# A change to a kernel

A Trainium2 kernel in raw Bass. Each change is traced through the code before it is run; then its result is given, and at the end why.

## The inputs

From the reference program:

~~~python
kernel_name = 'mk_gnn_resnorm_d4_gnn_r64_4beec7'
~~~

The reference program's inputs, by name, type and shape:

~~~text
x: float32 [100000, 64]
src: int32 [50000]
dst: int32 [50000]
edge_attr_32: float32 [50000, 32]
L0_gnn_ws0: float32 [64, 128]
L0_gnn_wn0: float32 [64, 128]
L0_gnn_b0: float32 [128]
L0_gnn_ws1: float32 [128, 128]
L0_gnn_wn1: float32 [128, 128]
L0_gnn_b1: float32 [128]
L0_gnn_ws2: float32 [128, 64]
L0_gnn_wn2: float32 [128, 64]
L0_gnn_b2: float32 [64]
L1_gnn_W1: float32 [64, 64]
L1_gnn_b1: float32 [64]
L1_gnn_W2: float32 [64, 64]
L1_gnn_b2: float32 [64]
L2_gnn_W1: float32 [64, 64]
L2_gnn_b1: float32 [64]
L2_gnn_W2: float32 [64, 64]
L2_gnn_b2: float32 [64]
L3_gnn_mW1: float32 [160, 128]
L3_gnn_mb1: float32 [128]
L3_gnn_mW2: float32 [128, 64]
L3_gnn_mb2: float32 [64]
L3_gnn_uW1: float32 [128, 128]
L3_gnn_ub1: float32 [128]
L3_gnn_uW2: float32 [128, 64]
L3_gnn_ub2: float32 [64]
~~~

## The kernel

This version passes the check below. Parts that the changes do not touch are left out, as marked.

~~~python
import concourse.bass as bass
from concourse import mybir
from contextlib import ExitStack
F32, BF16, I32, U8 = mybir.dt.float32, mybir.dt.bfloat16, mybir.dt.int32, mybir.dt.uint8
ALU = mybir.AluOpType
ACT = mybir.ActivationFunctionType
AX = mybir.AxisListType
P = 128
NT = 16
BN = P * NT
GT = 8
ET = 8
HT = 4
D = 64
H = 128
DE = 32
EPS = 1e-5
RB = 8
RING = RB * ET
IX = 4 * ET
SKEWS = 4
STEP = P // SKEWS
class Sizes:
    def __init__(self, nodes, edges):
# ... lines 25 to 32 left out
        self.rows = self.nb * BN
        assert nodes < self.rows - BN
        self.pad_node = (self.nb - 1) * BN
        self.wide = -(-(self.tiles + NT) // P) * P
def build(nc, z, a, out):
    ctx = ExitStack()
    NB = z.nb
    EB = z.eb
    def sb(name, shape, dt=F32):
# ... lines 42 to 51 stand in the diff
        if name in POOL_DMAS:
            key = kept(name)
            if key not in soft:
                soft[key] = ctx.enter_context(nc.semaphore(key))
            return soft[key]
        if name not in names:
            names[name] = sets[current[0]][len(names)]
        return names[name]
    def since(name):
        return base.get(kept(name), 0) if name in POOL_DMAS else first[0]
    def carry(name, count):
        base[kept(name)] = since(name) + count
# ... lines 64 to 71 left out
    def start_at_one(sp, semaphores):
        for s in semaphores:
            sp.sem_clear(s)
            sp.sem_inc(s, 1)
    def now(uses):
        return uses + (1 + first[0])
    def before(uses):
        return uses + first[0]
    def landed(name, uses, dmas=1):
        return uses * (16 * dmas) + (16 * dmas + since(name))
# ... lines 82 to 124 left out
    HOT = NT * P
    RING_D, RING_H = SKEWS * RING * (D + 1), RING * H
    arena = sb("arena", [P, RING_D + 2 * HOT])
# ... lines 128 to 142 left out
    ix_now = sb("ix_now", [P, 2 * IX], I32)
    ix_dst = sb("ix_dst", [P, 2 * IX], I32)
    def setup():
        pro = ExitStack()
        def tb(name, shape, dt=F32):
            return pro.enter_context(nc.sbuf_tensor(name, shape, dt))
# ... lines 149 to 151 left out
        def part(n, dt=I32):
# ... lines 153 to 165 left out
        sc = part(12 * 32, F32)[0:32, :].rearrange("p (k n) -> p k n", k=12)
        sc_i = part(8 * 32)[0:32, :].rearrange("p (k n) -> p k n", k=8)
# ... lines 168 to 171 left out
        skew = tb("skew", [P, z.wide // P], I32)
# ... lines 173 to 180 left out
        NW = z.wide // P
        with nc.Block() as block:
            n_loads = [0]
            @block.sync
            def _(sp):
# ... lines 186 to 232 left out
                for at in range(0, left, NT):
                    n = min(NT, left - at)
                    for table in (win_d, skew_d):
                        sp.dma_start(table[z.tiles + at:z.tiles + at + n].rearrange("(o n) -> o n", o=1), zero_i[:, 0:n]).then_inc(S("tabs2"), 16)
# ... lines 237 to 239 left out
                with nc.allow_non_contiguous_dma(reason="a table of a few hundred numbers, once"):
                    sp.dma_start(kw[:, :], win_d.rearrange("(c p) -> p c", p=P)).then_inc(S("tabs4"), 16)
                    sp.dma_start(skew[:, :], skew_d.rearrange("(c p) -> p c", p=P)).then_inc(S("tabs4"), 16)
# ... lines 243 to 246 left out
            def _(pool):
# ... lines 248 to 257 left out
                pool.iota(sc_i[:, 0, :], pattern=[[1, 32]], base=0, channel_multiplier=32).then_inc(S("iotas"), 1)
                pool.iota(tid_i[:, :], pattern=[[P, NW]], base=0, channel_multiplier=1).then_inc(S("iotas"), 1)
                pool.wait_ge(S("tabs4"), 32)
                pool.wait_ge(S("kw2"), 1)
                for c in range(NW):
                    if c >= 2:
                        pool.wait_ge(S("winf"), c - 1)
# ... lines 265 to 271 stand in the diff
                def step(ins):
                    k[0] += 1
                    ins.then_inc(S("chain"), 1)
                    ve.wait_ge(S("chain"), k[0])
                V = nc.vector
                for w in (wg1, wg2, wi1, wi2, wm1e, wm2, wu2):
                    last = V.memset(w[:, :], 0.0)
                last.then_inc(S("zeroed"), 1)
# ... lines 280 to 301 left out
                ve.sem_inc(S("listed"), 1)
# ... lines 303 to 318 left out
                C, INC, EXC, ENDS, A, B, CC, DD = range(8)
                step(V.tensor_copy(sc[:, C, :], ps[0][0:32, 0:32]))
                step(V.tensor_tensor_scan(sc[:, INC, :], ones[0:32, :], sc[:, C, :], 0.0, ALU.mult, ALU.add))
                V.tensor_copy(sc[:, 10, 0:1], sc[:, INC, 31:32]).then_inc(S("tot"), 1)
# ... lines 323 to 325 left out
                step(V.tensor_tensor(sc[:, EXC, :], sc[:, ENDS, :], sc[:, C, :], ALU.subtract))
                step(V.tensor_copy(sc_i[:, 1, :], sc[:, EXC, :]))
                step(V.tensor_scalar(sc_i[:, 3, :], sc_i[:, 1, :], 7, None, ALU.logical_shift_right))
                step(V.tensor_copy(sc[:, A, :], sc_i[:, 3, :]))
                step(V.tensor_scalar(sc_i[:, 2, :], sc_i[:, 1, :], 5, None, ALU.logical_shift_right))
                step(V.tensor_copy(sc[:, 8, :], sc_i[:, 2, :]))
                step(V.tensor_scalar(sc[:, B, :], sc[:, 8, :], float(STEP), float(P), ALU.mult, ALU.add))
                step(V.tensor_tensor(sc[:, B, :], sc[:, ENDS, :], sc[:, B, :], ALU.is_gt))
# ... lines 334 to 343 stand in the diff
                step(V.tensor_scalar(sc[:, CC, :], sc[:, 11, :], float(z.tiles - NT), None, ALU.is_lt))
                step(V.tensor_tensor(sc[:, B, :], sc[:, B, :], sc[:, CC, :], ALU.mult))
                step(V.tensor_reduce(viol[0:32, 1:2], sc[:, B, :], AX.X, ALU.add))
                V.tensor_tensor(viol[:, 2:3], viol[:, 0:1], viol[:, 1:2], ALU.add).then_inc(S("viol"), 1)
                step(V.tensor_scalar(sc_i[:, 1, :], sc_i[:, 3, :], 1.0, None, ALU.add))
                step(V.tensor_scalar(sc_i[:, 4, :], sc_i[:, 3, :], RING - 1, None, ALU.bitwise_and))
                step(V.tensor_scalar(sc_i[:, 5, :], sc_i[:, 1, :], RING - 1, None, ALU.bitwise_and))
                step(V.tensor_tensor(sc_i[:, 6, :], sc_i[:, 6, :], sc_i[:, 4, :], ALU.add))
                step(V.tensor_scalar(sc[:, A, :], sc[:, A, :], float(z.etiles - 1), None, ALU.min))
                V.tensor_copy(sc_i[:, 3, :], sc[:, A, :]).then_inc(S("pref"), 1)
                ve.wait_ge(S("violp"), 1)
                step(V.tensor_scalar(sc[0:1, CC, 0:1], ps[2][0:1, 0:1], 1.0, None, ALU.min))
                step(V.tensor_copy(flag[0:1, 0:1], sc[0:1, CC, 0:1]))
                ve.wait_ge(S("tabs4"), 32)
# ... lines 358 to 364 stand in the diff
                    step(V.tensor_scalar(upper, iota[:, :], skew_f[:, c:c + 1], None, ALU.is_ge))
                    step(V.tensor_tensor(apart, win_f[:, c % 2, 0, :], win_f[:, c % 2, 1, :], ALU.subtract))
                    step(V.tensor_tensor(apart, apart, upper, ALU.mult))
                    step(V.tensor_tensor(win_f[:, c % 2, 2, :], apart, win_f[:, c % 2, 1, :], ALU.add))
                    ve.sem_inc(S("winf"), 1)
# ... lines 370 to 372 left out
                ve.wait_ge(S("wins"), NW)
            @block.tensor
            def _(pe):
                for s in range(steps):
                    pe.wait_ge(S("ohs"), 2 * s + 2)
                    for k in range(CH):
                        last = pe.matmul(ps[0][0:32, 0:32], oh[:, s % 2, 0, k, :], oh[:, s % 2, 1, k, :],
                                         start=(s + k == 0), stop=(s == steps - 1 and k == CH - 1))
                    last.then_inc(S("hist"), 1)
                pe.wait_ge(S("tot"), 1)
                pe.wait_ge(S("poolc"), 4)
                pe.matmul(ps[1][0:32, 0:1], tri[:, :], sc[:, 10, 0:1], start=True, stop=True).then_inc(S("rowp"), 1)
                pe.wait_ge(S("viol"), 1)
                pe.matmul(ps[2][0:1, 0:1], viol[:, 2:3], ones[:, 0:1], start=True, stop=True).then_inc(S("violp"), 1)
                for c in range(NW):
                    pe.wait_ge(S("winf"), c + 1)
                    if c >= 2:
                        pe.wait_ge(S("wins"), c - 1)
# ... lines 391 to 396 stand in the diff
    g_dst = g_dst.bitcast(I32)
    g_small = sb("g_small", [P, 4])
    g_ix = sb("g_ix", [P, 3], I32)
    BIG = 1 << 22
    class General:
        def __init__(self, sums, width, table=None, direct=None):
            self.sums, self.width, self.table, self.direct = sums, width, table, direct
        def sync(self, sp):
            W = self.width
# ... lines 406 to 408 left out
            def tile(m, t):
                k = m * ET + t
                sp.wait_ge(S("g_same"), before(k))
                sp.dma_start(g_dst[:, :], a["dst_rows"][bass.ds(k, 1), :].rearrange("o e -> (o e)").partition_broadcast(P)).then_inc(S("g_dst"), 16)
                if self.direct is not None:
                    sp.wait_ge(S("g_sum"), before(k))
                    block = self.direct[bass.ds(m * ET * P, ET * P), :].rearrange("(p t) f -> p t f", t=ET)
                    sp.dma_start(g_rows[:, 0:W], block[:, t, :]).then_inc(S("g_direct"), 16)
# ... lines 417 to 419 left out
        def gpsimd(self, pool):
            W = self.width
# ... lines 422 to 426 left out
            with pool.Fori(0, z.etiles) as k:
                pool.wait_ge(S("g_ix"), now(k))
                gate(pool)
                if self.table is not None:
                    pool.wait_ge(S("g_sum"), before(k))
                    gate(pool)
                    pool.indirect_dma_start(out=g_rows[:, 0:W], out_offset=None, in_=self.table,
                                            in_offset=bass.IndirectOffsetOnAxis(ap=g_ix[:, 0:1], axis=0)).then_inc(S("g_rows"), 16)
                pool.indirect_dma_start(out=g_old[:, 0:W], out_offset=None, in_=self.sums,
                                        in_offset=bass.IndirectOffsetOnAxis(ap=g_ix[:, 1:2], axis=0)).then_inc(S("g_old"), 16)
# ... lines 437 to 441 left out
                pool.wait_ge(S("g_put"), landed("g_put", k))
                pool.sem_inc(S("g_stored"), 1)
            pool.sem_inc(S("g_all"), 1)
        def vector(self, ve):
            W = self.width
            V = nc.vector
            V.memset(store_a[0][:, 0:NT * W], 0.0).then_inc(S("g_zero"), 1)
            if self.table is None and self.direct is None:
                V.memset(g_rows[:, 0:W], 1.0).then_inc(S("g_zero"), 1)
            ve.wait_ge(S("g_mask"), before(2))
            with ve.Fori(0, z.etiles) as k:
                c = [0]
                def step(ins):
                    c[0] += 1
                    ins.then_inc(S("g_chain"), 1)
                    ve.wait_ge(S("g_chain"), before(k * 6 + c[0]))
# ... lines 458 to 460 left out
                V.tensor_scalar(g_same[:, :], g_dst[:, :], dst_f[:, bass.ds(k, 1)], None, ALU.is_equal).then_inc(S("g_same"), 1)
# ... lines 462 to 470 left out
                ve.wait_ge(S("g_old"), landed("g_old", k))
                V.tensor_tensor(g_new[:, 0:W], ps[0][:, 0:W], g_old[:, 0:W], ALU.add).then_inc(S("g_new"), 1)
        def tensor(self, pe):
            W = self.width
            if self.table is None and self.direct is None:
                pe.wait_ge(S("g_zero"), before(2))
            with pe.Fori(0, z.etiles) as k:
                pe.wait_ge(S("g_same"), now(k))
                pe.wait_ge(S("g_new"), before(k))
                if self.table is not None or self.direct is not None:
                    pe.wait_ge(S("g_rows" if self.direct is None else "g_direct"), landed("g_rows" if self.direct is None else "g_direct", k))
                pe.matmul(ps[0][:, 0:W], g_same[:, :], g_rows[:, 0:W], start=True, stop=True).then_inc(S("g_sum"), 1)
# ... lines 483 to 489 stand in the diff
    def both_ways(eng, general, windows):
        way = eng.value_load(flag[0:1, 0:1], min_val=0, max_val=1)
# ... lines 492 to 496 left out
    def bodies(eng, body, by=2, behind=2):
# ... lines 498 to 503 left out
    def exists(m):
        return not isinstance(m, int) or m < NB
    def has_edges(m):
        return not isinstance(m, int) or m < EB
    def exists_before(m):
        return not isinstance(m, int) or m > 0
# ... lines 510 to 513 left out
    def gate(pool):
        pool.sem_inc(S("passed"), 1)
    def slot_rows(s, W, pitch):
        return ring[:, s * pitch:s * pitch + W]
    LEAD = 3
    def gather_pool(pool, table, W, pitch, parts):
# ... lines 520 to 529 stand in the diff
                for t in range(k * n, k * n + n):
# ... lines 531 to 537 stand in the diff
        if n:
            with pool.Fori(1, n + 1) as it:
                for v in range(RB):
                    block(it * RB + v, v, it * (RB // 2) + v // 2, it * 2 + v // 4)
        for m in range((n + 1) * RB, EB):
            block(m, m % RB, m // 2, m // 4)
    def hot_matrices(at, q, pairs=False):
# ... lines 545 to 547 left out
    def one_hots(ve, m, q, at, pairs=False):
        V = nc.vector
# ... lines 550 to 573 left out
    def sums(pe, tiles, out, W, at, places):
# ... lines 575 to 577 left out
        for j in tiles:
            for k in range(n):
                rows = arena[:, bass.ds(places[k][j - first] * W, W)]
                wide = W == D and j % GT < GT - 1
                hot = hot_matrices(at, j // GT, True)[:, k, j % GT, :] if n == 2 else hot_matrices(at, j // GT)[:, j % GT, :]
                last = pe.matmul(out(j, 2) if wide else out(j, 1), hot,
                                 both(rows) if wide else rows, start=(k == 0), stop=(k == n - 1))
        return last
    def group(ap, q, W=D):
        return ap[:, q * GT * W:(q + 1) * GT * W]
    def tiles3(ap, W=D):
# ... lines 589 to 591 left out
    def row(b, W=D, n=GT):
# ... lines 593 to 595 left out
    def norm_center(ve, m, pre, act_groups=()):
        V = nc.vector
# ... lines 598 to 610 left out
    def norm_square(act, m, q, pre, by_act=False, adds=False):
        A = nc.scalar
        if by_act:
            act.wait_ge(S(f"nm{q}"), now(m))
            for j in range(GT):
                last = A.activation(store_a[1][:, (NT + q * GT + j) * D:(NT + q * GT + j + 1) * D], pre(q)[:, j * D:(j + 1) * D], ACT.Square,
                                    bias=stat[:, q, 1, j:j + 1], accum_out=stat[:, q, 2, j:j + 1])
            last.then_inc(S(f"vs{q}"), 1)
        elif adds:
            act.wait_ge(S(f"xc{q}"), now(m))
            act.wait_ge(S(f"sd{q}"), before(m))
            for j in range(GT):
                last = A.activation(sq[q][:, j * D:(j + 1) * D], tmp[0][q][:, j * D:(j + 1) * D], ACT.Square,
# ... lines 624 to 633 left out
    def norm_apply(act, m, q, pre, to):
        act.wait_ge(S(f"shift{q}"), now(m))
        for j in range(GT):
            last = nc.scalar.activation(group(to, q)[:, j * D:(j + 1) * D], pre(q)[:, j * D:(j + 1) * D], ACT.Identity,
                                        bias=stat[:, q, 5, j:j + 1], scale=stat[:, q, 4, j:j + 1])
        last.then_inc(S(f"out{q}"), 1)
    def norm_var(ve, m, act_groups=()):
# ... lines 641 to 644 left out
    def norm_out(ve, m, to, act_groups=()):
        V = nc.vector
# ... lines 647 to 658 left out
    class Pass:
        ahead = 3
        double = True
        W = D
        pitch = D
        parts = ("agg0", "agg1")
# ... lines 665 to 672 left out
        def load_index(self, sp, c):
            sp.dma_start(ix_now[:, bass.ds((c % 2) * IX, IX)], src_ix[:, bass.ds(c * IX, IX)]).then_inc(S("ix"), 16)
        def sync_rows_first(self, sp):
            pass
# ... lines 677 to 693 stand in the diff
        def sync_rows(self, sp, m, i, u, v):
            self.next_index(sp, m, i, v)
        def sync_loop(self, sp, windows):
# ... lines 697 to 722 left out
            def body(m, i, u, v):
                if windows and self.next_lists and isinstance(m, int) and m == NB - 1:
                    self.lists_ahead(sp)
                if windows:
                    to = (u + self.skew_lead) % 2
                    self.sync_rows(sp, m, i, u, v)
                    skew = lambda: self.skewed(sp, m + self.skew_lead, i + (u + self.skew_lead - to) // 2, to)
# ... lines 730 to 754 left out
        def sync_end(self, sp):
            self.store(sp, NB - 1, (NB - 1) % 2)
            for u in range(2):
                sp.wait_ge(S(f"put{u}"), before(16 * len(self.stores) * (NB // 2)))
# ... lines 759 to 766 left out
        def inputs_in(self, eng, i, u):
            eng.wait_ge(S(f"in{u}"), landed(f"in{u}", i, len(self.loads)))
        def stored(self, eng, i, u):
            eng.wait_ge(S(f"put{u}"), before(i * 16 * len(self.stores)))
        def sums_here(self, ve, m, i, u, q, windows):
# ... lines 772 to 774 left out
            ve.wait_ge(S(f"sums{u}"), landed(f"sums{u}", i))
            return group(general_sums(u, D), q)
        two_windows = False
        skew_lead = 2
# ... lines 779 to 809 stand in the diff
            return ps[q]
        def bank_free(self, pe, m, q):
            pe.wait_ge(S(f"mean{q}"), before(m))
# ... lines 813 to 820 stand in the diff
                 D, self.hot_at(u), places).then_inc(S(f"agg{q}"), 1)
        def hot_at(self, u):
            if self.two_windows:
                return RING * self.pitch + u * 2 * HOT
            return RING_D + u * HOT
        hot_used = ("agg0", "agg1")
# ... lines 827 to 842 left out
        def stow(self, sp, m, u):
            for q in range(2):
                sp.wait_ge(S(f"narrow{q}"), now(m))
            sp.dma_start(kept_block(m, self.two_windows), kept_bytes(u, self.two_windows)).then_inc(S(f"stow{u}"), 16)
        def load_kept(self, sp, m, u):
            sp.dma_start(kept_bytes(u, self.two_windows), kept_block(m, self.two_windows)).then_inc(S(f"kept{u}"), 16)
# ... lines 849 to 901 left out
        def emit(self):
            self.other = next_pass(self.number)
            with nc.Block() as block:
                @block.sync
                def _(sp):
# ... lines 907 to 913 left out
                def _(pool):
                    both_ways(pool, lambda: self.gen.gpsimd(pool), lambda: self.gpsimd_windows(pool))
                @block.vector
                def _(ve):
# ... lines 918 to 922 left out
                def _(act):
                    both_ways(act, lambda: self.scalar_loop(act, False), lambda: self.scalar_loop(act, True))
                @block.tensor
                def _(pe):
# ... lines 927 to 931 left out
    def pair_transposes(pe, src, bank):
        for r in range(GT // 2):
            last = pe.transpose(bank[:, r * P:(r + 1) * P], src[:, r * P:(r + 1) * P], ident[:, :])
        return last
    def pair_products(pe, lhs, w, bank, starts=True):
        for r in range(GT // 2):
            last = pe.matmul(bank[:, r * P:(r + 1) * P], lhs[:, r * P:(r + 1) * P], w[:, :], start=starts,
                             stop=starts or r == GT // 2 - 1)
        return last
    class Sage2(Pass):
# ... lines 942 to 944 left out
        two_windows = True
# ... lines 946 to 1048 left out
    class Gcn1(Pass):
# ... lines 1050 to 1052 left out
        two_windows = True
# ... lines 1054 to 1184 left out
    class Gin(Pass):
# ... lines 1186 to 1215 left out
        def bias(self, ve):
# ... lines 1217 to 1227 left out
            for k in range(3):
                at = slice(k * 32, k * 32 + 32)
# ... lines 1230 to 1265 left out
        def tensor(self, pe, m, i, u, windows):
# ... lines 1267 to 1281 left out
            for q in range(2):
                pe.wait_ge(S(f"relu{q}"), now(m))
                pe.wait_ge(S(f"last{q}"), before(m))
# ... lines 1285 to 1287 left out
    CT = 4
    def tile_transposes(pe, src, bank):
        for r in range(CT):
            last = pe.transpose(bank[:, r * P:(r + 1) * P], src[:, r * P:(r + 1) * P], ident[:, :])
        return last
    def tile_products(pe, lhs, w, bank):
        for r in range(CT):
            last = pe.matmul(bank[:, r * P:(r + 1) * P], lhs[:, r * P:(r + 1) * P], w, start=True, stop=True)
        return last
    class Chunks(Pass):
        parts = ("agg0", "agg1", "agg2", "agg3")
        hot_used = ("agg1", "agg3")
        def places(self, m, c):
            return places_of(m, range(c * CT, c * CT + CT), self.two_windows) if exists(m) else None
# ... lines 1302 to 1310 stand in the diff
            sums(pe, range(c * CT, c * CT + CT), lambda j, n: ps[c][:, (j % CT) * W:(j % CT + n) * W],
                 W, self.hot_at(u), places).then_inc(S(f"agg{c}"), 1)
        def collect(self, pe, m, i, u, q, places):
# ... lines 1314 to 1321 left out
    class Sage0(Chunks):
        pitch = D + 1
        ahead = 2
# ... lines 1325 to 1334 stand in the diff
                             a["x_cols"][:, bass.ds(m * BN, BN)].rearrange("f (r k n) -> f r k n", k=2, n=P)[:, :, k, :]).then_inc(S(f"in{u}"), 16)
        def half(self, u, tiles, k, own):
            part = slice(0, D) if k == (1 if own else 0) else slice(D, P)
            return load_a[u][part, tiles[0] * P:(tiles[-1] + 1) * P].rearrange("f (r k n) -> f r k n", k=2, n=P)[:, :, k, :]
        def take(self, ve, m, i, u, q, windows):
            if not exists(m):
                return
            V = nc.vector
            for c in (2 * q, 2 * q + 1):
# ... lines 1344 to 1350 left out
                else:
                    ve.wait_ge(S(f"sums{u}"), landed(f"sums{u}", i))
# ... lines 1353 to 1360 left out
        def vector_loop(self, ve, windows):
            for q in range(2):
                nc.vector.memset(load_b[q][:, :], 0.0).then_inc(S("zeros"), 1)
            if windows:
                nc.vector.memset(tiles3(arena[:, 0:RING_D], D + 1)[:, :, D:D + 1], 1.0).then_inc(S("zeros"), 1)
# ... lines 1366 to 1393 left out
        def scalar(self, act, m, i, u, windows):
            A = nc.scalar
# ... lines 1396 to 1416 left out
        def evacuate(self, act, m, u, c):
            act.wait_ge(S(f"tr{c}"), now(m))
            at = (c % 2) * 2 * P
            for k in range(2):
                last = nc.scalar.activation(self.half(u, range(c * CT, c * CT + CT), k, own=False),
# ... lines 1422 to 1435 left out
        def front(self, pe, m, i, u, windows, ended=None):
# ... lines 1437 to 1440 left out
            def turn(c):
                pe.wait_ge(S(f"mean{c}"), now(m))
                former("ev", c)
                for r in range(CT // 2):
                    last = pe.transpose(ps[4][:, ((c % 2) * 2 + r) * P:((c % 2) * 2 + r + 1) * P],
                                        load_b[c // 2][:, ((c % 2) * 2 + r) * P:((c % 2) * 2 + r + 1) * P], ident[:, :])
                last.then_inc(S(f"tr{c}"), 1)
            def hidden(c):
                pe.wait_ge(S(f"ev{c}"), now(m))
                former("rel", c)
                for k, w in enumerate((w0s, w0)):
                    pair = lambda t: t.rearrange("f (r k n) -> f r k n", k=2, n=P)[:, :, k, :]
                    last = pe.matmul(pair(ps[5]), w[:, :], pair(load_a[u][:, c * 512:(c + 1) * 512]), start=True, stop=True)
# ... lines 1454 to 1478 left out
    class Sage1(Chunks):
        W = H
        pitch = H
        ahead = 2
        two_windows = True
# ... lines 1484 to 1503 left out
        def take(self, ve, m, i, u, q, windows):
# ... lines 1505 to 1507 left out
            for c in (2 * q, 2 * q + 1):
# ... lines 1509 to 1515 left out
                for r in range(CT):
                    last = nc.vector.scalar_tensor_tensor(
# ... lines 1518 to 1524 left out
        def degrees(self, ve):
            V = nc.vector
            T, L = z.tiles, z.tiles // 2
            above, root = load_b[0][:, 0:T], load_b[1][:, 0:T]
            parts = [(slice(0, L), sq[0][:, 0:L]), (slice(L, T), sq[1][:, 0:L])]
# ... lines 1530 to 1561 left out
        def scalar(self, act, m, i, u, windows):
            A = nc.scalar
# ... lines 1564 to 1592 left out
                    former("n2", c)
                    tile_products(pe, (tp, tq)[c // 2][c % 2], w2[:, :], ps[6 + c % 2]).then_inc(S(f"mm{c}"), 1)
    class Messages(Pass):
# ... lines 1596 to 1601 stand in the diff
                    def general():
                        def index(c):
                            for buf, ix in ((ix_now, src_ix), (ix_dst, dst_ix)):
                                sp.dma_start(buf[:, bass.ds((c % 2) * IX, IX)], ix[:, bass.ds(c * IX, IX)]).then_inc(S("ix"), 16)
                        def edges(m, u):
                            sp.dma_start(load_a[u][0:DE, 0:ET * P], a["edge_cols"][:, bass.ds(m * ET * P, ET * P)]).then_inc(S(f"in{u}"), 16)
# ... lines 1608 to 1611 left out
                        def body(m, i, u, v, c):
                            if v % 4 == 0 and exists(m + 4):
                                sp.wait_ge(S("tr1"), before(m))
                                sp.wait_ge(S("ix"), landed("ix", c, 2))
# ... lines 1616 to 1620 left out
                            sp.dma_start(msg_t[bass.ds(m * ET * P, ET * P), :].rearrange("(p t) f -> p (t f)", p=P),
                                         store_b[u][:, 0:ET * D]).then_inc(S(f"put{u}"), 16)
# ... lines 1623 to 1628 left out
                        for u in range(2):
                            sp.wait_ge(S(f"put{u}"), before(16 * (NB // 2)))
# ... lines 1631 to 1633 left out
                def _(pool):
                    def general():
                        def body(m, v, c):
                            if v % 4 == 0:
                                pool.wait_ge(S("ix"), landed("ix", c, 2))
                            for h in range(2):
                                pool.wait_ge(S(f"tr{h}"), before(m))
                                gate(pool)
                                for t in range(HT):
                                    for k, ix in enumerate((ix_now, ix_dst)):
# ... lines 1644 to 1650 stand in the diff
                                    body(it * RB + v, v, it * 2 + v // 4)
                        for m in range(NB // RB * RB, NB):
                            body(m, m % RB, m // 4)
                    both_ways(pool, general, lambda: None)
                @block.vector
                def _(ve):
                    def general():
                        for u in range(2):
                            nc.vector.memset(load_a[u][:, :], 0.0).then_inc(S("zeros"), 1)
                        def body(m, i, u):
                            ve.wait_ge(S(f"put{u}"), before(i * 16))
                            for h in range(2):
                                ve.wait_ge(S(f"mm{h}"), now(m))
                                nc.vector.tensor_tensor(tiles3(store_b[u][:, h * HT * D:(h + 1) * HT * D]),
                                                        tiles3(ps[4 + h], P)[:, :, 0:D], row(bm2r, D, HT), ALU.add).then_inc(S(f"msg{h}"), 1)
# ... lines 1666 to 1668 left out
                def _(act):
# ... lines 1670 to 1678 left out
                    both_ways(act, general, lambda: None)
                @block.tensor
                def _(pe):
# ... lines 1682 to 1688 stand in the diff
                            for h in range(2):
                                pe.wait_ge(S(f"ev{h}"), now(m))
                                pe.wait_ge(S(f"rel{h}"), before(m))
                                pe.matmul(ps[2 + h], wm1[:, :], tp[h][:, :], start=True, stop=False)
                                pe.matmul(ps[2 + h], wm1e[:, :], load_a[u][:, h * 512:(h + 1) * 512], start=False, stop=True).then_inc(S(f"hid{h}"), 1)
                            for h in range(2):
                                pe.wait_ge(S(f"rel{h}"), now(m))
                                pe.wait_ge(S(f"msg{h}"), before(m))
# ... lines 1697 to 1724 stand in the diff
            return m + 2 if kind == "m" else m * 2 + c // 2
        def wait_former(self, eng, signal, kind, c, m, windows):
            s = c % 2
            if kind == "m":
                eng.wait_ge(S(f"m{signal}{s}"), before(m + 2))
                if not isinstance(m, int) or m > 0:
# ... lines 1731 to 1737 left out
        def load_index(self, sp, c):
            for buf, ix in ((ix_now, src_ix), (ix_dst, dst_ix)):
                sp.dma_start(buf[:, bass.ds((c % 2) * IX, IX)], ix[:, bass.ds(c * IX, IX)]).then_inc(S("ix"), 16)
        def load_edges(self, sp, n, u):
            sp.dma_start(self.edges(u)[0:DE, :], a["edge_cols"][:, bass.ds(n * ET * P, ET * P)]).then_inc(S(f"edges{u}"), 16)
# ... lines 1743 to 1749 left out
        def sync_rows(self, sp, m, i, u, v):
            if has_edges(m + 3):
                sp.wait_ge(S("mhid1"), now(m + 1))
                self.load_edges(sp, m + 3, 1 - u)
            self.next_index(sp, m, i, v)
        def gpsimd_windows(self, pool):
            def block(m, v, i, c):
                u = v % 2
                if v % 4 == 0 and (not isinstance(c, int) or c >= 2):
# ... lines 1759 to 1765 stand in the diff
                    for t in range(HT):
                        for k, ix in enumerate((ix_now, ix_dst)):
# ... lines 1768 to 1774 stand in the diff
            if n:
                with pool.Fori(1, n + 1) as it:
                    for v in range(RB):
                        block(it * RB + v, v, it * (RB // 2) + v // 2, it * 2 + v // 4)
            for m in range((n + 1) * RB, EB):
                block(m, m % RB, m // 2, m // 4)
        def message(self, ve, m, h):
            n = m + 2
            ve.wait_ge(S(f"mmm{h}"), now(n))
            nc.vector.tensor_tensor(tiles3(ring[:, bass.ds((n % RB) * (ET * D) + h * HT * D, HT * D)]),
                                    tiles3(ps[6 + h], P)[:, :, 0:D], row(bm2r, D, HT), ALU.add).then_inc(S(f"msum{h}"), 1)
# ... lines 1786 to 1859 left out
        def scalar(self, act, m, i, u, windows):
# ... lines 1861 to 1868 left out
            if exists(m + 1):
                self.turned(act, "u", 0, m + 1, windows)
            norm_root(act, m)
# ... lines 1872 to 1878 stand in the diff
                pe.wait_ge(S(f"own{c // 2}"), now(m))
                source = load_a[c // 2][:, s * 512:(s + 1) * 512]
            self.wait_former(pe, "ev", kind, c, m, windows)
            tile_transposes(pe, source, ps[2 + s]).then_inc(S(f"{kind}tr{s}"), 1)
        def hidden(self, pe, kind, c, m, i, u, windows):
# ... lines 1884 to 1886 left out
            if kind == "m":
                pe.wait_ge(S(f"edges{u}"), landed(f"edges{u}", i + 1))
# ... lines 1889 to 1891 left out
                pe.matmul(ps[4 + s], wu1[:, :], tp[s][:, :], start=True, stop=True).then_inc(S(f"uhid{s}"), 1)
        def products(self, pe, kind, c, m, windows):
            n, s = self.use(kind, c, m), c % 2
# ... lines 1895 to 1908 stand in the diff
                 D, self.hot_at(u), places).then_inc(S(f"agg{q}"), 1)
        def tensor_loop(self, pe, windows):
# ... lines 1911 to 1955 left out
    class Degrees(Pass):
        loads = ()
        stores = ()
        def emit(self):
            mine = same_set()
            with nc.Block() as block:
                @block.sync
                def _(sp):
# ... lines 1964 to 1973 left out
                def _(pool):
                    both_ways(pool, lambda: self.gen.gpsimd(pool), lambda: None)
                @block.vector
                def _(ve):
# ... lines 1978 to 1984 left out
                def _(pe):
# ... lines 1986 to 2034 left out
~~~

## The check

Each version is built for the chip and then run in the instruction-level simulator with its race detector on. The run must end, and the outputs must be finite and agree with the reference within bounds. A version can fail by a data race, a semaphore race, a deadlock, NaN or inf, wrong values, a read of memory that it has not written, or a refusal by the build. The simulator fills memory that was never written with NaN and refuses most reads of bytes that still belong to an earlier tile.

## Change 1, to the kernel above

~~~diff
--- before.py
+++ after.py
@@ -42,10 +42,10 @@
         return ctx.enter_context(nc.sbuf_tensor(name, shape, dt))
     def dram(name, shape, dt=F32):
         return nc.dram_tensor(name, shape, dt).ap()
-    sets = [[ctx.enter_context(nc.semaphore(f"set{k}_{i}")) for i in range((64, 77)[k])] for k in range(2)]
+    sets = [[ctx.enter_context(nc.semaphore(f"set{k}_{i}")) for i in range((66, 79)[k])] for k in range(2)]
     names, current = {}, [0]
     soft, base, first = {}, {}, [0]
-    POOL_DMAS = ("wing0", "wing1", "rows0", "rows1", "pair00", "pair01", "pair10", "pair11", "g_rows", "g_old", "g_put")
+    POOL_DMAS = ("rows00", "rows01", "rows10", "rows11", "g_rows", "g_old", "g_put")
     def kept(name):
         return f"{name}_{current[0]}" if name[0:2] == "g_" else name
     def S(name):
@@ -265,7 +265,7 @@
                     for k, ix in enumerate((kw, kw2)):
                         pool.indirect_dma_start(
                             out=win_g[:, c % 2, k, :], out_offset=None, in_=a["dst_rows"],
-                            in_offset=bass.IndirectOffsetOnAxis(ap=ix[:, c:c + 1], axis=0)).then_inc(S(f"wing{c % 2}"), 16)
+                            in_offset=bass.IndirectOffsetOnAxis(ap=ix[:, c:c + 1], axis=0)).then_inc(S(f"rows0{c % 2}"), 16)
             @block.vector
             def _(ve):
                 k = [0]
@@ -334,10 +334,10 @@
                 step(V.tensor_scalar(sc_i[:, 2, :], sc_i[:, 2, :], SKEWS - 1, None, ALU.bitwise_and))
                 step(V.tensor_scalar(sc_i[:, 7, :], sc_i[:, 2, :], 5, None, ALU.logical_shift_left))
                 step(V.tensor_scalar(sc_i[:, 6, :], sc_i[:, 2, :], 6, None, ALU.logical_shift_left))
-                step(V.tensor_scalar(sc_i[:, 1, :], sc_i[:, 0, :], 4, 3, ALU.logical_shift_right, ALU.logical_shift_left))
+                step(V.tensor_scalar(sc_i[:, 1, :], sc_i[:, 0, :], 3, 2, ALU.logical_shift_right, ALU.logical_shift_left))
                 step(V.tensor_copy(sc[:, CC, :], sc_i[:, 1, :]))
                 step(V.tensor_tensor(sc[:, DD, :], sc[:, A, :], sc[:, CC, :], ALU.subtract))
-                step(V.tensor_scalar(sc[:, CC, :], sc[:, DD, :], float(2 * ET - 2), None, ALU.is_gt))
+                step(V.tensor_scalar(sc[:, CC, :], sc[:, DD, :], float(2 * HT - 2), None, ALU.is_gt))
                 step(V.tensor_tensor(sc[:, B, :], sc[:, B, :], sc[:, CC, :], ALU.add))
                 step(V.tensor_scalar(sc[:, CC, :], sc[:, DD, :], float(-ET), None, ALU.is_lt))
                 step(V.tensor_tensor(sc[:, B, :], sc[:, B, :], sc[:, CC, :], ALU.add))
@@ -358,7 +358,7 @@
                 V.tensor_scalar(kw2[:, :], kw[:, :], 1.0, None, ALU.add).then_inc(S("kw2"), 1)
                 step(V.tensor_copy(skew_f[:, :], skew[:, :]))
                 for c in range(NW):
-                    ve.wait_ge(S(f"wing{c % 2}"), 32 * (c // 2 + 1))
+                    ve.wait_ge(S(f"rows0{c % 2}"), 32 * (c // 2 + 1))
                     if c >= 2:
                         ve.wait_ge(S("wint"), c - 1)
                     step(V.tensor_scalar(win_f[:, c % 2, 0:2, :], win_g[:, c % 2, :, :], tid[:, c:c + 1], None, ALU.add))
@@ -391,6 +391,8 @@
                     for k in range(3):
                         last = pe.transpose(ps[4 + c % 2][:, k * P:(k + 1) * P], win_f[:, c % 2, k, :], ident[:, :])
                     last.then_inc(S("wint"), 1)
+        for u in range(2):
+            carry(f"rows0{u}", 32 * ((NW + 1 - u) // 2))
         pro.close()
     g_rows, g_old, g_new, g_same, g_low, g_mask, g_dst = (
         arena[:, RING_D + k * P:RING_D + (k + 1) * P] for k in range(7))
@@ -483,7 +485,8 @@
     def pass_over(p):
         if p.table is not None:
             for u in range(2):
-                carry(f"rows{u}", 16 * ET * ((EB + 1 - u) // 2))
+                for h in range(2):
+                    carry(f"rows{u}{h}", 16 * HT * ((EB + 1 - u) // 2))
             carry("g_rows", 16 * z.etiles)
         for name in ("g_old", "g_put"):
             carry(name, 16 * z.etiles)
@@ -520,10 +523,11 @@
         def block(m, v, i, c):
             if v % 4 == 0 and (not isinstance(c, int) or c >= 2):
                 pool.wait_ge(S("ix"), landed("ix", c - 2))
-            if not isinstance(m, int) or m >= 2:
-                pool.wait_ge(S(f"rows{v % 2}"), landed(f"rows{v % 2}", i - 1, ET))
             n = ET // len(parts)
             for k, summed in enumerate(parts):
+                name = f"rows{v % 2}{k * n // HT}"
+                if k * n % HT == 0 and (not isinstance(m, int) or m >= 2):
+                    pool.wait_ge(S(name), landed(name, i - 1, HT))
                 if not isinstance(m, int) or m >= LEAD:
                     pool.wait_ge(S(summed), before(m - (LEAD - 1)))
                 gate(pool)
@@ -531,7 +535,7 @@
                     at = v * ET + t
                     pool.indirect_dma_start(
                         out=slot_rows(at, W, pitch), out_offset=None, in_=table,
-                        in_offset=bass.IndirectOffsetOnAxis(ap=ix_now[:, at:at + 1], axis=0)).then_inc(S(f"rows{v % 2}"), 16)
+                        in_offset=bass.IndirectOffsetOnAxis(ap=ix_now[:, at:at + 1], axis=0)).then_inc(S(name), 16)
         for m in range(min(RB, EB)):
             block(m, m, m // 2, m // 4)
         n = max(EB - RB, 0) // RB
@@ -677,17 +681,19 @@
         next_lists = ((ix_now, src_ix),)
         def lists_ahead(self, sp):
             for u in range(2):
-                sp.wait_ge(S(f"rows{u}"), landed(f"rows{u}", (EB + 1 - u) // 2 - 1, ET))
+                for h in range(2):
+                    sp.wait_ge(S(f"rows{u}{h}"), landed(f"rows{u}{h}", (EB + 1 - u) // 2 - 1, HT))
             for buf, ix in self.next_lists:
                 sp.dma_start(buf[:, :], ix[:, 0:2 * IX]).then_inc(S("next_lists"), 16)
-        rows_signal, rows_dmas, lists = "rows", ET, 1
+        rows_signal, rows_dmas, lists = "rows", HT, 1
         def next_index(self, sp, m, i, v):
             if v % 4 == 2 and exists(m + 6):
                 c = m // 4 if isinstance(m, int) else self.chunk
                 for k in range(2):
-                    name = f"{self.rows_signal}{k}"
-                    sp.wait_ge(S(name), landed(name, i, self.rows_dmas))
-                    sp.sem_inc(S("copying"), 1)
+                    for h in range(2):
+                        name = f"{self.rows_signal}{k}{h}"
+                        sp.wait_ge(S(name), landed(name, i, self.rows_dmas))
+                        sp.sem_inc(S("copying"), 1)
                 if not isinstance(c, int) or c >= 1:
                     sp.wait_ge(S("ix"), landed("ix", c - 1, self.lists))
                 self.load_index(sp, c + 2)
@@ -779,31 +785,37 @@
         skew_late = False
         lead = 3
         SKEW_DMAS = 3 * (SKEWS - 1)
-        def rows_in(self, pe, m, i, u):
-            if not has_edges(m):
+        def parts_of(self, m, i, u):
+            return ([(m - 1, i + u - 1, 1 - u, 1)] if exists_before(m) and has_edges(m - 1) else []), [(m, i, u, 0)] if has_edges(m) else []
+        def rows_in(self, pe, m, i, u, q):
+            if not exists_before(m):
+                q = 1
+            for e, n, v, h in self.parts_of(m, i, u)[q]:
+                if self.two_windows:
+                    pe.wait_ge(S(f"rows{v}{h}"), landed(f"rows{v}{h}", n, HT))
+                else:
+                    pe.wait_ge(S(f"skew{v}{h}"), landed(f"skew{v}{h}", n, self.SKEW_DMAS))
+        def rows_landed(self, sp, e, n, v, h):
+            sp.wait_ge(S(f"rows{v}{h}"), landed(f"rows{v}{h}", n, HT))
+        def skewed(self, sp, m, i, u):
+            if self.two_windows:
                 return
-            if self.two_windows:
-                pe.wait_ge(S(f"rows{u}"), landed(f"rows{u}", i, ET))
-            else:
-                pe.wait_ge(S(f"skew{u}"), landed(f"skew{u}", i, self.SKEW_DMAS))
-        def rows_landed(self, sp, m, i, u):
-            sp.wait_ge(S(f"rows{u}"), landed(f"rows{u}", i, ET))
-        def skewed(self, sp, m, i, u):
-            if self.two_windows or not has_edges(m):
-                return
-            self.rows_landed(sp, m, i, u)
-            sp.sem_inc(S("copying"), 1)
-            if not isinstance(m, int) or m >= 2:
-                sp.wait_ge(S("agg0"), before(m - 1))
-            sp.sem_inc(S("copying"), 1)
-            W, at = self.pitch, (m % RB) * ET
-            last = (at + (RING - 1)) % RING
+            W = self.pitch
             def ring_of(k, slot, n):
                 return bass.ds((slot + k * RING) * W, n * W)
-            for k in range(1, SKEWS):
-                low = k * STEP
-                for a, b, to, source, n in ((low, P, at, at, ET), (0, low, at, at + 1, ET - 1), (0, low, last, at, 1)):
-                    sp.dma_start(arena[a:b, ring_of(k, to, n)], arena[a:b, ring_of(0, source, n)]).then_inc(S(f"skew{u}"), 16)
+            for q, part in enumerate(self.parts_of(m, i, u)):
+                for e, n, v, h in part:
+                    self.rows_landed(sp, e, n, v, h)
+                    sp.sem_inc(S("copying"), 1)
+                    if q == 0 and (not isinstance(m, int) or m >= 2):
+                        sp.wait_ge(S("agg0"), before(m - 1))
+                        sp.sem_inc(S("copying"), 1)
+                    at = ((e + RB) % RB) * ET + h * HT
+                    last = (at + (RING - 1)) % RING
+                    for k in range(1, SKEWS):
+                        low = k * STEP
+                        for a, b, to, source, w in ((low, P, at, at, HT), (0, low, at, at + 1, HT - 1), (0, low, last, at, 1)):
+                            sp.dma_start(arena[a:b, ring_of(k, to, w)], arena[a:b, ring_of(0, source, w)]).then_inc(S(f"skew{v}{h}"), 16)
         def places(self, m, q):
             return places_of(m, range(q * GT, q * GT + GT), self.two_windows) if exists(m) else None
         def bank(self, u, q):
@@ -813,8 +825,7 @@
         def collect(self, pe, m, i, u, q, places):
             if not exists(m):
                 return
-            if q == 0:
-                self.rows_in(pe, m, i, u)
+            self.rows_in(pe, m, i, u, q)
             pe.wait_ge(S(f"hot{q}"), now(m))
             self.bank_free(pe, m, q)
             sums(pe, range(q * GT, q * GT + GT), lambda j, n: self.bank(u, q)[:, (j % GT) * D:(j % GT + n) * D],
@@ -1302,9 +1313,8 @@
         def collect_chunk(self, pe, m, i, u, c, places):
             if not exists(m):
                 return
-            if c == 0:
-                self.rows_in(pe, m, i, u)
             if c % 2 == 0:
+                self.rows_in(pe, m, i, u, c // 2)
                 pe.wait_ge(S(f"hot{c // 2}"), now(m))
             pe.wait_ge(S(f"mean{c}"), before(m))
             W = self.pitch
@@ -1325,10 +1335,10 @@
         loads = (None, None)
         stores = ((s1_t, store_a, H, ("s13",)), (n1_t, store_b, H, ("n13",)))
         consumed = ("hid3",)
-        def rows_landed(self, sp, m, i, u):
-            if isinstance(m, int) and m == 0:
+        def rows_landed(self, sp, e, n, v, h):
+            if isinstance(e, int) and e == 0:
                 sp.wait_ge(S("zeros"), before(3))
-            super().rows_landed(sp, m, i, u)
+            super().rows_landed(sp, e, n, v, h)
         def load_block(self, sp, m, u):
             for k in range(2):
                 sp.dma_start(self.half(u, range(NT), k, own=True),
@@ -1596,6 +1606,7 @@
         def emit(self):
             mine = same_set()
             gathered = store_a
+            mine_in = ("g_old", "g_put")
             with nc.Block() as block:
                 @block.sync
                 def _(sp):
@@ -1644,7 +1655,7 @@
                                         to, at = t * P + k * D, v * ET + h * HT + t
                                         pool.indirect_dma_start(
                                             out=gathered[h][:, to:to + D], out_offset=None, in_=x3_t,
-                                            in_offset=bass.IndirectOffsetOnAxis(ap=ix[:, at:at + 1], axis=0)).then_inc(S(f"pair0{h}"), 16)
+                                            in_offset=bass.IndirectOffsetOnAxis(ap=ix[:, at:at + 1], axis=0)).then_inc(S(mine_in[h]), 16)
                         if NB >= RB:
                             with pool.Fori(0, NB // RB) as it:
                                 for v in range(RB):
@@ -1682,7 +1693,7 @@
                     def general():
                         def body(m, i, u):
                             for h in range(2):
-                                pe.wait_ge(S(f"pair0{h}"), landed(f"pair0{h}", m, 2 * HT))
+                                pe.wait_ge(S(mine_in[h]), landed(mine_in[h], m, 2 * HT))
                                 pe.wait_ge(S(f"ev{h}"), before(m))
                                 tile_transposes(pe, gathered[h], ps[h]).then_inc(S(f"tr{h}"), 1)
                             pe.wait_ge(S(f"in{u}"), landed(f"in{u}", i))
@@ -1697,28 +1708,20 @@
                                 tile_products(pe, tq[h], wm2[:, :], ps[4 + h]).then_inc(S(f"mm{h}"), 1)
                         bodies(pe, body)
                     both_ways(pe, general, lambda: None)
+            for name in mine_in:
+                carry(name, 16 * 2 * HT * NB)
     class Update(Pass):
         loads = ((x3_t, load_b, D),)
         stores = ((out, store_a, D, ("out0", "out1")),)
         consumed = ("pre0", "pre1")
         MINE = GT * P
-        rows_signal, rows_dmas, lists = "pair", 2 * ET, 2
+        rows_dmas, lists = 2 * HT, 2
         PAIRS = 4
         place = 0
         def pairs(self, k, h):
             if k < 2:
                 return store_a[h][:, NT * D + k * 512:NT * D + (k + 1) * 512]
             return store_b[h][:, (k - 2) * 512:(k - 1) * 512]
-        def next_index(self, sp, m, i, v):
-            if v % 4 == 2 and exists(m + 6):
-                c = m // 4 if isinstance(m, int) else self.chunk
-                for k in range(2):
-                    for h in range(2):
-                        sp.wait_ge(S(f"pair{k}{h}"), landed(f"pair{k}{h}", i, 2 * HT))
-                        sp.sem_inc(S("copying"), 1)
-                if not isinstance(c, int) or c >= 1:
-                    sp.wait_ge(S("ix"), landed("ix", c - 1, self.lists))
-                self.load_index(sp, c + 2)
         def edges(self, u):
             return load_a[u][:, self.MINE:self.MINE + ET * P]
         def use(self, kind, c, m):
@@ -1759,7 +1762,7 @@
                     pool.wait_ge(S("ix"), landed("ix", c - 2, 2))
                 for h in range(2):
                     if not isinstance(m, int) or m >= 2:
-                        pool.wait_ge(S(f"pair{u}{h}"), landed(f"pair{u}{h}", i - 1, 2 * HT))
+                        pool.wait_ge(S(f"rows{u}{h}"), landed(f"rows{u}{h}", i - 1, 2 * HT))
                     if not isinstance(m, int) or m >= self.PAIRS:
                         pool.wait_ge(S(f"mtr{h}"), before(m - (self.PAIRS - 1)))
                     gate(pool)
@@ -1768,7 +1771,7 @@
                             to, at = t * P + k * D, v * ET + h * HT + t
                             pool.indirect_dma_start(
                                 out=self.pairs(v % self.PAIRS, h)[:, to:to + D], out_offset=None, in_=x3_t,
-                                in_offset=bass.IndirectOffsetOnAxis(ap=ix[:, at:at + 1], axis=0)).then_inc(S(f"pair{u}{h}"), 16)
+                                in_offset=bass.IndirectOffsetOnAxis(ap=ix[:, at:at + 1], axis=0)).then_inc(S(f"rows{u}{h}"), 16)
             for m in range(min(RB, EB)):
                 block(m, m, m // 2, m // 4)
             n = max(EB - RB, 0) // RB
@@ -1872,7 +1875,7 @@
         def turn(self, pe, kind, c, m, i, u, windows):
             n, s = self.use(kind, c, m), c % 2
             if kind == "m":
-                pe.wait_ge(S(f"pair{u}{c}"), landed(f"pair{u}{c}", i + 1, 2 * HT))
+                pe.wait_ge(S(f"rows{u}{c}"), landed(f"rows{u}{c}", i + 1, 2 * HT))
                 source = self.pairs((self.place + 2) % self.PAIRS, c)
             else:
                 pe.wait_ge(S(f"mean{c // 2}"), now(m))
@@ -1895,14 +1898,12 @@
             pe.wait_ge(S(f"{kind}rel{s}"), now(n))
             self.wait_former(pe, "sum", kind, c, m, windows)
             tile_products(pe, tq[s], (wm2 if kind == "m" else wu2)[:, :], ps[6 + s]).then_inc(S(f"{kind}mm{s}"), 1)
-        def rows_landed(self, sp, m, i, u):
-            for h in range(2):
-                sp.wait_ge(S(f"msum{h}"), now(m))
+        def rows_landed(self, sp, e, n, v, h):
+            sp.wait_ge(S(f"msum{h}"), now(e))
         def collect(self, pe, m, i, u, q, places):
             if not exists(m):
                 return
-            if q == 0:
-                self.rows_in(pe, m, i, u)
+            self.rows_in(pe, m, i, u, q)
             pe.wait_ge(S(f"hot{q}"), now(m))
             pe.wait_ge(S(f"mean{q}"), before(m))
             sums(pe, range(q * GT, q * GT + GT), lambda j, n: ps[q][:, (j % GT) * D:(j % GT + n) * D],
~~~

### Trace

1. The hunks, in order.
 - `sets` grows from (64, 77) to (66, 79). POOL_DMAS drops `wing*`, `rows0/1` and `pair*` and gains `rows00..rows11`.
 - Setup window gathers now count on `rows00/rows01`, with a `carry` at the end.
 - The window check uses `>>3, <<2` and `2 * HT - 2`.
 - `pass_over` carries four row counters, and `gather_pool` waits and increments per half.
 - `lists_ahead` and `next_index` wait four counters.
 - `rows_in`, `rows_landed` and `skewed` work on half blocks; `skew{u}` becomes `skew{v}{h}`.
 - `collect` and `collect_chunk` wait for rows per group q.
 - Sage0 takes the new signature.
 - Messages uses `g_old/g_put` and carries them.
 - Update uses `rows` for `pair`, and its `rows_landed` waits one `msum{h}`.

2. Semaphore total. Before: 64+77 = 141, plus soft 2+2+4+3*2 = 14, which is 155. After: 66+79 = 145, plus 4+6 = 10, which is 155. The core has 256, and the printed total has not grown. `skew` needs two more names per pass, and each set has two more.

3. Do the carried bases hold? In setup, c of parity u adds 32 for `(NW + 1 - u) // 2` values of c, which is what `carry(f"rows0{u}", ...)` adds. Each pass adds 16*HT per half and block, over `(EB + 1 - u) // 2` blocks, again as carried. Messages adds 2*HT DMAs per block and half over NB blocks: `16 * 2 * HT * NB`. It does so only on the general path, the only printed one where g_ counters are read. Counts agree.

4. Gather order. With two parts n = 4, names h0, h1, a wait at each. With four parts n = 2: k = 0,1 give h0, k = 2,3 give h1, and `k * n % HT == 0` waits at k = 0 and 2. Block m waits for m-2 on the same counter before any new increment, so one round is in flight per gather counter.

5. Which edge tiles does group q of block m need? Old: the check allowed A+1 up to 15 past CC while `rows_in` offered tiles to 8m+7. These agree if the tables are one block late, and the special case `if not exists_before(m): q = 1` fits that. The table construction is left out. With that shift the new bound is A+1 <= 8m+4q-1. Group 0 waits for half 1 of m-1 (to 8m-1); group 1 for half 0 of m (to 8m+3). These match exactly, and a graph outside the tighter bound goes to the general path.

6. `parts_of` indices. m = 2i+u. For u = 0 the previous block is (i-1, v=1); for u = 1 it is (i, v=0). `i + u - 1, 1 - u` gives both. For m = 0 only (0,0,0,0) exists, and both groups wait for it. For m = EB group 0 waits for the last half 1 if that block exists.

7. Skew bytes. Half (e,h) writes its four slots and the low partitions of the slot before. For (m,0) that is slots 8m..8m+3 and 8m-1. Group 0 of m reads starts up to 8m-2, group 1 of m-1 up to 8m-6, and old ring data 64 slots back is far below the window. Sources are only the half's own four slots, so waiting one `msum{h}` or one rows counter is enough. No overlapping bytes found. Nine DMAs per half agree with `SKEW_DMAS`.

8. Is one round in flight per skew counter? The issuer's throttle is `if q == 0 and (...): sp.wait_ge(S("agg0"), before(m - 1))`, meaning agg0 of block m-2 has been counted. For half 1: `skewed(m)` issues (m-1,1), whose previous user of the same name is (m-3,1). Its PE wait is in group 0 of block m-2, ahead of that agg0. Ordered.

9. For half 0: `skewed(m)` issues (m,0) on `skew{u}0`; the previous user is (m-2,0). The PE waits for that one in group 1 of block m-2, after group 0 and its agg0. With numbers: `skewed(3)` waits agg0 of block 1, which covers the wait for (0,1) only. It then issues (2,1) and (3,0). The round (1,0) on `skew10` is waited for by `rows_in(pe, 1, 0, 1, 1)`, which PE may not have reached. Nine DMAs of (3,0) can then increment `skew10` while the wait for 16*9 is open, and (1,0) need not have landed.

10. Did the old code close this? There `skew{u}` was waited for at q == 0 of block m, before agg0 of m, and the next round was issued after that agg0. Moving the half-0 wait to group 1 took it out from under `agg0`; no agg1 wait was added for q = 1. In Chunks likewise: agg0 is chunk 0, the half-0 wait stands before chunk 2.

11. Can another wait close it? `rows_landed(m,0)` needs the gather of block m, which waits for agg of m-3, too early. In Update, `msum0` of block m comes from PE work near step m-2; whether that follows group 1's collect is in left-out lines. Sync's loads and stores around `skew()` are also left out. `skew_late = False` suggests, without proving, that the skew is issued early. The Trainium skill's DMA page warns that two DMAs in flight sharing one semaphore let a wait pass before the earlier one has landed, which is this case.

12. The rest. `next_index` waits both halves of blocks m and m+1 before reloading indices, as before. Sage0's `zeros` wait precedes the first copy of e = 0. Update waits 2*HT on `rows{u}{h}` on issue, index reload and transposes alike. No cycle was found: a gather needs agg of m-3, which needs only earlier halves.

13. Weighing. Bytes, counts and bases hold in the printed lines. The one opening is `skew{v}0`: its wait moved past the signal that throttles its next increments. Every non-`two_windows` pass on the window path meets it unless left-out lines order it. The forecast is a semaphore race, with doubt left for those lines.

Verdict before the run: it fails with a semaphore race (chance of passing: 35 in 100).

### Result

The version failed with a semaphore race.

~~~text
SemaphoreRace: SP (I-28268) increments semaphore 171:set1_5 from 145 to 161 and is not ordered after PE (I-31583)'s wait for it >= 145, which can be met by SP (I-28067) (incremented it to 17), SP (I-28068) (incremented it to 33), SP (I-28069) (incremented it to 49), SP (I-28070) (incremented it to 65), SP (I-28071) (incremented it to 81), SP (I-28072) (incremented it to 97), SP (I-28073) (incremented it to 113), SP (I-28074) (incremented it to 129), SP (I-28075) (incremented it to 145) and also by SP (I-28068) (incremented it to 33), SP (I-28069) (incremented it to 49), SP (I-28070) (incremented it to 65), SP (I-28071) (incremented it to 81), SP (I-28072) (incremented it to 97), SP (I-28073) (incremented it to 113), SP (I-28074) (incremented it to 129), SP (I-28075) (incremented it to 145) and this update: on hardware the wait may pass after either.
~~~

## Trying a fix

Steps 9 and 10 found this: PE's wait for 145 is 1 plus nine DMAs of 16, likely `skew10` for half (1,0), and SP's 145 to 161 is the first DMA of (3,0), issued after agg0 of block 1 alone.

~~~diff
--- before.py
+++ after.py
@@ -808,6 +808,6 @@
                     self.rows_landed(sp, e, n, v, h)
                     sp.sem_inc(S("copying"), 1)
-                    if q == 0 and (not isinstance(m, int) or m >= 2):
-                        sp.wait_ge(S("agg0"), before(m - 1))
+                    if not isinstance(m, int) or m >= 2:
+                        sp.wait_ge(S(self.parts[q * len(self.parts) // 2]), before(m - 1))
                         sp.sem_inc(S("copying"), 1)
                     at = ((e + RB) % RB) * ET + h * HT
~~~

Half 0 now waits for agg1 of block m-2, or agg2 in Chunks, which PE signals after its group 1 wait for the previous round; half 1 keeps agg0. No semaphore is added and the counts match. The risk is a deadlock, if left-out PE work before that signal needs a later Sync DMA, or a second race hidden behind the first. Group 1 of block m-2 appears to need only earlier halves, so passing is more likely. Chance of passing: 75 in 100.

The patched version passed the check.

The run confirms that ordering half 0's copies after agg1, or agg2 in Chunks, cures the race without the deadlock the forecast feared; the patched version was not run on a chip. It gives up some overlap: where no other wait already held them back that long, these copies can no longer start before group 1's sums of block m-2 have ended, or in Chunks before chunk 2's have. Naming `skew10` guesses at left-out name assignment. No run tested the other hunks alone, such as the new `carry` lines.

## Why change 1 failed

The rule behind the message: an increment that a wait did not count, but that could help to meet it in place of a counted one, must be ordered after that wait, or after the increments it counted. The Trainium skill's DMA page gives the harm on a chip: two DMAs in flight on one semaphore can let a wait pass before the first has landed, so a matmul may read stale rows. Before the change, the one wait per block stood ahead of agg0.

The trace in hindsight. Steps 9 and 10 decided it. Step 9 has a false phrase: agg0 of block 1 "covers the wait for (0,1) only". It also follows block 0's waits for (0,0); what it does not cover is (1,0), so the conclusion stands. Step 9 also leaves the starting 1 out of the wait. It passes over block 0, which by step 6 awaits (0,0) before its agg0 too; the counted copies of that round are thus ordered before the next ones.

Step 3's "Each pass adds 16*HT per half and block" is false for Update. That pass now puts 2*HT gathers per half and block on `rows{u}{h}`, while `pass_over` carries HT at most, so step 13's claim that counts and bases hold is false there too. Update stores `out`, so it is likely the last pass; the patched version keeps these lines and passed.

Step 11 left open an ordering by unseen Sync or Update lines; the first result shows that in at least one pass nothing ordered the pair. Step 12's "a gather needs agg of m-3" is false for Update, whose gathers wait for `mtr{h}` instead. Step 5 leaned on left-out table lines; the patched version, which keeps the tighter window check of change 1, passed.

To carry over. When a wait on a reused DMA counter moves to a later point on the consuming engine, check, for each counter separately, that the signal throttling the next round of increments is posted after the new place, or that the increments the wait counts are otherwise ordered before that round.
